# A change to a kernel

A Trainium2 kernel in raw Bass. Each change is traced through the code before it is run; then its result is given, and at the end why.

## The inputs

The reference program's inputs, by name, type and shape:

~~~text
x: float32 [1250, 512]
src: int32 [41250]
dst: int32 [41250]
L0_gnn_W1_l: float32 [512, 512]
L0_gnn_b1: float32 [512]
L0_gnn_W1_r: float32 [512, 512]
L0_gnn_W2_l: float32 [512, 512]
L0_gnn_b2: float32 [512]
L0_gnn_W2_r: float32 [512, 512]
L0_ffn_router_w1: float32 [128, 512]
L0_ffn_router_b1: float32 [128]
L0_ffn_router_w2: float32 [8, 128]
L0_ffn_router_b2: float32 [8]
L0_ffn_norm_s_w: float32 [512]
L0_ffn_norm_s_b: float32 [512]
L0_ffn_norm_t_w: float32 [512]
L0_ffn_norm_t_b: float32 [512]
L0_ffn_sp_in_w: float32 [4, 1536, 512]
L0_ffn_sp_in_b: float32 [4, 1536]
L0_ffn_sp_out_w: float32 [4, 512, 512]
L0_ffn_sp_out_b: float32 [4, 512]
L0_ffn_tq_w: float32 [4, 512, 512]
L0_ffn_tq_b: float32 [4, 512]
L0_ffn_tk_w: float32 [4, 512, 512]
L0_ffn_tk_b: float32 [4, 512]
L0_ffn_tv_w: float32 [4, 512, 512]
L0_ffn_tv_b: float32 [4, 512]
L0_ffn_tp_w: float32 [4, 512, 512]
L0_ffn_tp_b: float32 [4, 512]
L0_ffn_cross_in_w: float32 [1536, 512]
L0_ffn_cross_in_b: float32 [1536]
L0_ffn_cross_out_w: float32 [512, 512]
L0_ffn_cross_out_b: float32 [512]
L0_ffn_norm_mlp_w: float32 [512]
L0_ffn_norm_mlp_b: float32 [512]
L0_ffn_mlp_w1: float32 [2048, 512]
L0_ffn_mlp_b1: float32 [2048]
L0_ffn_mlp_w2: float32 [512, 2048]
L0_ffn_mlp_b2: float32 [512]
~~~

## The kernel

This version passes the check below. Parts that the changes do not touch are left out, as marked.

~~~python
from collections import namedtuple
from contextlib import ExitStack
import concourse.bass as bass
from concourse import mybir
F32 = mybir.dt.float32
F32R = mybir.dt.float32r
BF16 = mybir.dt.bfloat16
I32 = mybir.dt.int32
ALU = mybir.AluOpType
ACT = mybir.ActivationFunctionType
AX = mybir.AxisListType
ds = bass.ds
T, D, H, HD, NEXP = 1250, 512, 8, 64, 4
P = 125
NT = T // P
KC = D // 128
E = 41250
EC = E // P
EQ, EJ = 110, 3
EG = 4
NG = -(-EC // EG)
EP = EG * NG
WD = 20
WK = WD * NT
TA = T + WD
# ... lines 26 to 28 left out
BANK = 512
# ... lines 30 to 32 left out
DCH = [(0, 418), (418, 416), (834, 416)]
NPC = len(DCH) * KC
# ... lines 35 to 51 left out
def Sems(make, prefix, names):
    names = names.split()
    return namedtuple(prefix, names)(*[make(f"{prefix}_{n}") for n in names])
class Chain:
    def __init__(self, eng, sem, base=0):
        self.eng, self.sem, self.base, self.n = eng, sem, base, 0
    def __call__(self, ins):
        self.n += 1
        ins.then_inc(self.sem, 1)
        self.eng.wait_ge(self.sem, self.base + self.n)
class Attn:
    def __init__(self, turn, causal):
        self.turn, self.causal = turn, causal
        self.S = NT // 2 if causal else NT
# ... lines 66 to 72 left out
        self.cum = [sum(len(r) for r in self.runs[:k]) for k in range(self.S + 1)]
# ... lines 74 to 83 left out
    def parts(self, n):
# ... lines 85 to 88 left out
        at = P * (big + 1)
        at += at % 2
        if at < 2 * BANK < at + P * (small + 1) and P * (small + 1) <= BANK:
            at = 2 * BANK
        return [(big, 0, big + 1, 0), (small, at, small + 1, big + 1)]
    def runs_of(self, k):
        found = []
        for bank, (j0, count) in enumerate(self.spans):
            for part, (_, _, blocks, first) in enumerate(self.parts(k)):
                lo, hi = max(j0, first), min(j0 + count, first + blocks)
                if lo < hi:
                    found.append((bank, part, lo, hi))
# ... lines 101 to 105 left out
    def run(self, n, bank):
        upto = sum(1 for r in self.runs[n % self.S] if r[0] <= bank)
# ... lines 108 to 121 left out
    def chunks(self, m):
        found = []
        for at, (pair, offset, count) in enumerate(self.pairs_of(m)):
            for c in range(count):
                s = 1 if self.causal and c == count - 1 else 0
                found.append((c, offset + 252 * c + 126 * s, 252 * at + 126 * s, 252 - 126 * s, c == 0, c == count - 1))
# ... lines 128 to 152 left out
def gnn_ffn_program(nc, x, src, dst, weights, qkv_bias, out_bias, row_bias, ln_cols, mlp_b1,
                    router_w1, router_w2, router_b1, router_b2, out):
    with ExitStack() as ctx:
        def sb(name, shape, dt=F32):
            return ctx.enter_context(nc.sbuf_tensor(name, shape, dt))
        def sem(name):
            return ctx.enter_context(nc.semaphore(name))
        F = sb("F", [128, 22872])
# ... lines 161 to 185 left out
        ps = ctx.enter_context(nc.psum_tensor("ps", [128, 8, BANK], F32))
# ... lines 187 to 192 left out
        AT = F[:, 0:NT * TA].rearrange("p (h d) -> p h d", h=NT)
        RW = rows(F[:, 12700:17820])
        ZT = cols(F[:, 17872:22872])
        XA = rows(F[:, 0:5120])
        e_base = 12700
        def eview(off, n, parts=P):
            return F[0:parts, e_base + off:e_base + off + n]
# ... lines 200 to 212 left out
        lowest = tb[0:P, 764:764 + NG]
        first_d = tb[0:1, 848:848 + NG].bitcast(I32)
        key_b = tb[0:P, 932:932 + EP].bitcast(BF16).rearrange("p (g c u) -> p g c u", c=EG, u=2)
        lo_b = (tb[0:P, 1264:1264 + (EG - EA) * NG].bitcast(BF16)
                .rearrange("p (g c u) -> p g c u", c=EG - EA, u=2))
        top = tb[0:1, 1430:1432]
        highest, ten = eview(2546, NG, P), eview(2630, NG, P)
        spans, above = eview(2714, NG, 1), eview(2800, NG - 8, 1)
        z_base = 17872
        def zview(off, r, g, c):
            return (F[0:P, z_base + off:z_base + off + r * g * c // 2].bitcast(BF16)
                    .rearrange("p (r g c) -> p r g c", r=r, g=g))
        oh_key = zview(0, RING, EG, WK)
        oh_lo = zview(RING * EG * WK // 2, RING, EG, 128)
        sq_lo = zview(RING * EG * (WK + 128) // 2, 2, EA, 128)
        QK = F[:, 0:10000].rearrange("p (j m t) -> p j m t", j=2, m=KC)
        V = rows(F[:, 10000:15120])
        XR = cols(F[:, 10000:15000])
        PW = F[:, 15120:17872].rearrange("p (b t) -> p b t", b=2)
        PB = PW[:, :, 0:T]
        ACC = rows(F[:, 0:5120])
        XL = rows(F[:, 4880:10000])
        YL = V
        w1r = w_raw[:, 0, :]
        w2r = F[:, 17820:17828]
        y_sum = brow[0:P, :]
        RT = cols(F[:, 12700:17700])
# ... lines 240 to 245 stand in the diff
        rsum = TB[0:P, 2, 0:4 * NT].rearrange("p (a n) -> p a n", a=2)
        rinv = TB[0:P, 2, 4 * NT:6 * NT]
        ngm = TB[0:P, 2, 64:68]
        comb = [TB[0:HD, b, 0:504] for b in range(2)]
        X0 = (cols(R[:, 0:5000]), cols(R[:, 5000:10000]))
        X1 = (cols(R[:, 10000:15000]), cols(R[:, 15000:20000]))
        Y = (rows(R[:, 10000:15120]), rows(R[:, 15120:20240]))
        AS = [[R[0:P, 20240 + 1250 * p + 625 * h:20240 + 1250 * p + 625 * h + 625]
               .rearrange("p (c d) -> p c d", c=5) for h in range(2)] for p in range(2)]
        HB = 12096
        AC = [R[0:P, 20240 + 418 * i:20658 + 418 * i] for i in range(5)]
        QSH = [R[:, HB:HB + 1250], R[:, HB + 1250:HB + 2500]]
        QSL = [R[:, HB + 2500:HB + 3750], R[:, HB + 3750:HB + 5000]]
        KS = [R[:, HB + 5000:HB + 6250], R[:, HB + 6250:HB + 7500]]
        VS = [R[0:P, HB + 7500 + 1280 * b:HB + 8780 + 1280 * b].rearrange("p (c n) -> p c n", c=NT) for b in range(2)]
        KT = R[:, HB + 10060:HB + 10374]
        K_CUTS = [slice(lo, min(lo + 314, T)) for lo in range(0, T, 314)]
        ident_r = R[0:P, HB + 10374:HB + 10374 + P + 1]
        mask_r = R[0:P, HB + 10500:HB + 10500 + P + 2]
# ... lines 265 to 272 left out
        def probs(K, m, p, offset, width):
            at = (2 * p + m % 2) * K.W + offset
            return R[0:P, at:at + width]
        def probs_run(K, n, p, part, lo, hi):
            m, (i, _, _, first) = K.group_of(n), K.parts(n)[part]
            offset, count = [(o, c) for pair, o, c in K.pairs_of(m) if not K.causal or pair == i // 2][0]
            return (probs(K, m, p, offset, 252 * count).rearrange("p (c s t) -> p c s t", s=2, t=P + 1)
                    [:, lo - first:hi - first, i % 2, 0:P])
        deg_d = nc.dram_tensor("deg_d", [NT, P], F32, kind="Internal").ap()
        mm_d = nc.dram_tensor("mm_d", [2, EC], F32, kind="Internal").ap()
        x1_d = nc.dram_tensor("x1_d", [NT, P, D], F32, kind="Internal").ap()
        zt_d = nc.dram_tensor("zt_d", [128, KC, T], F32, kind="Internal").ap()
        xt_d = nc.dram_tensor("xt_d", [128, KC, T], F32, kind="Internal").ap()
        qc_d = nc.dram_tensor("qc_d", [128, KC, T], F32, kind="Internal").ap()
        def passes(eng):
            widest = eng.value_load(flags[0:1, 1:2], min_val=0, max_val=T - 1)
            return eng.snap((widest * 205) >> 12)
        const_ok, small_in, w_split, w_used = (sem(n) for n in ("const_ok", "small_in", "w_split", "w_used"))
        w_in = [sem("w_in0"), sem("w_in1")]
        ln_names = "var std nrm tr ev lk"
# ... lines 293 to 299 stand in the diff
        pj = {n: Sems(sem, "prod_" + n, names) for n, names in
              dict(g="ps a v", qk="a", v="ps v", u="a v t", uc="ps v", m1="a v t", m2="ps a v").items()}
        A = Sems(sem, "att", "qin0 qin1 cut scores negmax exp tr hi lo pv inv ihi ilo bc bot post norm lk")
        KS_, KT_, KC_ = Attn(0, False), Attn(1, True), Attn(2, False)
        KT_.after(KS_)
        KC_.after(KT_)
        ag = [Sems(sem, f"agg{n}", "hi lo pe cnt dv") for n in range(2)]
        e = Sems(sem, "edge", "in_ lk tr mm mmd mmi base flags ev")
        key_ready, lo_sq, lo_ready, oh_used, at_zero, at_added = (
            sem(n) for n in ("key_ready", "lo_sq", "lo_ready", "oh_used", "at_zero", "at_added"))
        far = Sems(sem, "far", "lk ready used added")
        at_done = sem("at_done")
        r = Sems(sem, "router", "in_ sums tr col h he l i lk")
        bcol_in = [sem(f"bcol_in{i}") for i in range(4)]
        ocol_in = [sem(f"ocol_in{i}") for i in range(2)]
        row_in, row_free, xr_in, qc_st, qc_in, zt_in, x1_st, fin, out_st, biasq, mask_ok, ysum, xa_in, x_sum, xl_in, zt_st, held = (
            sem(n) for n in ("row_in", "row_free", "xr_in", "qc_st", "qc_in", "zt_in", "x1_st", "fin", "out_st",
                             "biasq", "mask_ok", "ysum", "xa_in", "x_sum", "xl_in", "zt_st", "held"))
        unit_ok, acc_ok = sem("unit_ok"), sem("acc_ok")
        def inverse_part(K, part):
            i0, i1, views = spread_views(K)[part]
# ... lines 321 to 325 left out
        def _(eng):
            def load_units(unit, count, dram):
                for j in range(count):
# ... lines 329 to 341 left out
                        for half in range(2):
                            for j, t in ((0, QSL), (1, KS)):
                                eng.dma_start(t[b][64 * half:64 * half + 64, :].bitcast(F32),
                                              QK[64 * b:64 * b + 64, j, hp, :]
                                              ).then_inc((A.qin0, A.qin1)[b], 16)
            eng.dma_start(s_i, src.rearrange("(q r) -> q r", q=EQ)).then_inc(e.in_, 16)
            eng.dma_start(d_i, dst.rearrange("(q r) -> q r", q=EQ)).then_inc(e.in_, 16)
            for n, (lo, hi) in enumerate(X_LOADS):
                eng.dma_start(XA[0:P, lo:hi, :], x[lo:hi, :, :].rearrange("i p f -> p i f")).then_inc(x_in[n], 16)
            eng.dma_start(lncol[:], ln_cols[:, 0:6, :]).then_inc(small_in, 16)
            eng.dma_start(b1g, ln_cols[:, 6, :]).then_inc(small_in, 16)
            eng.dma_start(b1col[:], mlp_b1).then_inc(small_in, 16)
            eng.dma_start(rt[:, 0:1], router_b1).then_inc(small_in, 16)
            eng.dma_start(rt[0:1, 8:16], router_b2).then_inc(small_in, 16)
            eng.wait_ge(e.mm, 2)
            eng.dma_start(mm_d.rearrange("m (q j) -> q m j", j=EJ), mm2.rearrange("q (m j) -> q m j", m=2)
                          ).then_inc(e.mmd, 16)
            eng.wait_ge(e.mmd, 16)
            for m in range(2):
# ... lines 361 to 367 stand in the diff
                          allow_slow_non_contiguous=True).then_inc(deg.mem, 16)
            eng.wait_ge(deg.mem, 32)
            eng.wait_ge(sp["h"].lo, NPC)
            for i in range(NT):
                eng.dma_start(x_again[i], x[i, :, :]).then_inc(xa_in, 16)
            eng.wait_ge(w_split, 30)
            eng.dma_start(w1r, router_w1).then_inc(r.in_, 16)
            eng.dma_start(w2r, router_w2).then_inc(r.in_, 16)
            with eng.Fori(0, NT) as i:
                eng.wait_ge(ysum, i + 1)
                eng.dma_start(x1_d[ds(i, 1), :, :].rearrange("a p f -> p (a f)"),
                              RW[0:P, ds(i, 1), :].rearrange("p a f -> p (a f)")).then_inc(x1_st, 16)
            eng.wait_ge(x1_st, 16 * NT)
            eng.wait_ge(r.i, 2)
            e_s = eng.value_load(idx_i[0:1, 0:1], min_val=0, max_val=NEXP - 1)
            load_units(UNIT["qs"], 2, e_s * 16 + S0)
            e_t = eng.value_load(idx_i[0:1, 1:2], min_val=0, max_val=NEXP - 1)
            eng.dma_start(bcol[:], qkv_bias[ds(e_s, 1), :, :].rearrange("a p c -> p (a c)")).then_inc(bcol_in[0], 16)
            eng.dma_start(ocol[:], out_bias[ds(e_s, 1), :, :].rearrange("a p c -> p (a c)")).then_inc(ocol_in[0], 16)
# ... lines 387 to 441 left out
        def _(eng):
# ... lines 443 to 450 left out
            for t, step, count in ((iota_b, 1, WK), (rt[0:1, 16:20], -1, 4)):
                eng.iota(t, pattern=[[step, count]], base=4 if step < 0 else 0, channel_multiplier=0,
# ... lines 453 to 457 left out
            eng.memset(F[0:P, 5120:NT * TA], 0.0).then_inc(at_zero, 1)
            eng.memset(ones_sq, 1.0).then_inc(at_zero, 1)
            def hi_part(to, a):
                return eng.tensor_tensor(to, a, zero[0:to.shape[0], :].to_broadcast(list(to.shape)), ALU.add)
# ... lines 462 to 478 left out
            def spread(K, hp):
                q = K.pairs0 + hp
                eng.wait_ge(A.inv, q + 1)
                if hp:
                    eng.wait_ge(A.bc, 3 * q)
                for part in range(2):
                    hi, lo, value = inverse_part(K, part)
                    eng.tensor_tensor(hi, value, zero[0:P, :].unsqueeze(2).unsqueeze(3).to_broadcast(list(hi.shape)),
                                      ALU.add).then_inc(A.ihi, 1)
                    eng.wait_ge(A.ihi, 2 * q + part + 1)
                    eng.tensor_tensor(lo, value, hi.bitcast(F32), ALU.subtract).then_inc(A.ilo, 1)
            def unit_r():
                eng.wait_ge(x1_st, 16 * NT)
                hi_part(ident_r[:, 0:P], ident[0:P, 0:P]).then_inc(unit_ok, 1)
                eng.tensor_tensor(ident_r[:, P:P + 1], zero[0:P, :], zero[0:P, :], ALU.add).then_inc(unit_ok, 1)
# ... lines 494 to 500 left out
            def residual_rows():
# ... lines 502 to 504 left out
                for i in range(NT):
# ... lines 506 to 509 left out
                    eng.tensor_tensor(y, y, brow[0:P, :], ALU.add).then_inc(y_ready, 1)
# ... lines 511 to 514 left out
            def cut_heads(K):
                for hp in range(H // 2):
                    for b in range(2):
# ... lines 518 to 523 left out
                        for part, sl in enumerate(K_CUTS):
                            keys, top_ = KS[b][64:128, sl], KT[64:128, 0:sl.stop - sl.start]
                            eng.tensor_tensor(top_, keys.bitcast(F32), zero[64:128, :].to_broadcast(list(top_.shape)),
                                              ALU.add).then_inc(A.cut, 1)
                            eng.wait_ge(A.cut, n0 + 2 + 2 * part)
                            eng.tensor_tensor(keys, keys.bitcast(F32), top_.bitcast(F32), ALU.subtract
                                              ).then_inc(A.cut, 1)
                            eng.wait_ge(A.cut, n0 + 3 + 2 * part)
# ... lines 532 to 539 left out
                        eng.sem_inc(held, 1)
                        eng.wait_ge(pj["v"].v, NT * (K.turn + 1))
                        vh = V[0:P, :, 128 * hp + 64 * b:128 * hp + 64 * b + 64]
                        eng.tensor_copy(VS[b][:, :, 0:64], vh).then_inc(A.cut, 1)
                        eng.wait_ge(A.cut, n0 + 12)
                        eng.sem_inc(held, 1)
                        eng.tensor_tensor(VS[b][:, :, 64:128], vh, VS[b][:, :, 0:64].bitcast(F32), ALU.subtract
                                          ).then_inc(A.cut, 1)
                    if hp:
                        if hp == 1:
                            eng.wait_ge(w_used, UNIT[("us", "ut", "uc")[K.turn]])
                        spread(K, hp - 1)
                u = UNIT[("us", "ut", "uc")[K.turn]]
                cut_units(u, u + ahead(K))
                if K.turn == 2:
                    residual_rows()
                eng.wait_ge(A.bc, 3 * (K.pairs0 + H // 2))
            eng.wait_ge(const_ok, 12)
            cut_units(0, 4)
# ... lines 559 to 565 stand in the diff
                eng.wait_ge(pj["g"].v, G1N + NT + i + 1)
                eng.sem_inc(held, 1)
                rw = RW[0:P, i, :]
                eng.tensor_tensor(rw, rw, x_again[i], ALU.add).then_inc(x_sum, 1)
            cut_units(UNIT["qs"], UNIT["us"])
            unit_r()
            cut_heads(KS_)
            cut_units(UNIT["us"] + ahead(KS_), UNIT["ut"])
            cut_heads(KT_)
            cut_units(UNIT["ut"] + ahead(KT_), UNIT["uc"])
            cut_heads(KC_)
            cut_units(UNIT["uc"] + ahead(KC_), UNIT["mlp"])
            for i in range(NT):
                tk = slice(P * i, P * i + P)
                eng.wait_ge(ln3.ev, i + 3)
                eng.tensor_tensor(X0[0][:, :, tk], ZT[:, :, tk], zero[:, :].unsqueeze(2).to_broadcast([128, KC, P]),
                                  ALU.add).then_inc(sp["m"].hi, 1)
            with eng.Fori(0, 2 * NQ) as q:
                for s in range(4):
                    cut_unit(q * 4 + (UNIT["mlp"] + s), s)
        @block.tensor
        def _(eng):
# ... lines 588 to 599 left out
            def product_cols(J, unit, X, free, n0=0, k_ready=None, k0=0, last=None, rows=None, tiles=None):
                for m in range(4):
                    eng.wait_ge(w_split, 2 * (unit + m) + 2)
                    if not isinstance(n0, int) or n0 + m >= 2:
                        eng.wait_ge(free, n0 + m - 1)
# ... lines 605 to 608 left out
                    def part(k, lo, n):
                        wk = slice(128 * k, 128 * k + 128)
                        return three(flat(m % 2)[:, lo:lo + n], w_hi[:, m, wk], w_lo[:, m, wk],
                                     X[0][:, k, lo:lo + n], X[1][:, k, lo:lo + n], k == 0, k == KC - 1)
                    if m == 0 and k_ready is not None:
                        for k in range(KC):
                            eng.wait_ge(k_ready, k0 + k + 1)
                            for lo, n in CHUNKS:
                                ins = part(k, lo, n)
                    else:
                        for lo, n in CHUNKS:
                            if m == 0 and tiles is not None:
                                eng.wait_ge(tiles, -(-(lo + n) // P))
                            for k in range(KC):
                                ins = part(k, lo, n)
                    ins.then_inc(w_used, 1)
            def product_part(J, i, k, unit, X, free, n0=0, ready=None, k0=0):
                if k == 0 and (not isinstance(n0, int) or n0 + i >= 2):
                    eng.wait_ge(free, n0 + i - 1)
# ... lines 628 to 632 left out
                ins = three(ps[0:P, 6 + i % 2, :], X[0][:, k, tk], X[1][:, k, tk],
# ... lines 634 to 641 left out
            def product_tile(J, i, unit, X, free, n0=0, ready=None, k0=0):
                for k in range(KC):
                    product_part(J, i, k, unit, X, free, n0, ready, k0)
            def product_rows(J, unit, X, free, n0=0, ready=None, k0=0, again=False, evicted=None,
                             chunks=None, held_at=()):
                for lo, hi in BLOCKS:
                    for k in range(KC):
                        if k == 0 and chunks is not None:
                            eng.wait_ge(chunks, KC * sum(1 for at, n in DCH if at < P * hi))
# ... lines 651 to 654 left out
                        for i in range(lo, hi):
                            tk = slice(P * i, P * i + P)
                            if k == 0 and i >= 8:
                                eng.wait_ge(free, n0 + i - 7)
                            elif k == 0 and again:
                                eng.wait_ge(free, n0 - NT + (i + 9 if i < 2 else i + 1))
                            if k == 0 and i in (2, 5) and evicted is not None:
                                eng.wait_ge(evicted[0], evicted[1] - (1 if i == 2 else 0))
                            for tile, came, count in held_at:
                                if k == 0 and i == tile:
                                    eng.wait_ge(came, count)
                            ins = three(ps[0:P, bank_of(i), :], X[0][:, k, tk], X[1][:, k, tk],
# ... lines 667 to 673 left out
            def piece(n, k):
                m, (lo, count) = n // len(DCH), DCH[n % len(DCH)]
                if k == 0:
                    eng.wait_ge(w_split, 2 * (UNIT["g1r"] + m) + 2)
                    eng.wait_ge(pj["g"].v, NT + n - 1)
                wk = slice(128 * k, 128 * k + 128)
                ins = three(ps[:, pair_bank(n), 0:count], w_hi[:, m, wk], w_lo[:, m, wk],
                            X0[0][:, k, lo:lo + count], X0[1][:, k, lo:lo + count], k == 0, k == KC - 1)
                if k == KC - 1:
                    ins.then_inc(pj["g"].ps, 1)
                    if n % len(DCH) == len(DCH) - 1:
                        eng.wait_ge(pj["g"].ps, NT + n + 1)
                        eng.sem_inc(w_used, 1)
            def gather_cols(nlo):
                A = ag[0]
                for c, (lo, n) in enumerate(DCH):
                    for k in range(NT):
                        s = NT * c + k
                        eng.wait_ge(A.hi, s + 1)
                        to = [ps[:, (4 * c + m) % 8, 0:n] for m in range(KC)]
# ... lines 694 to 700 stand in the diff
                            for m in range(KC):
                                eng.matmul(to[m], Y[0][0:P, k, feats[m]], AC[4][:, 0:n], start=False, stop=False)
                        for m in range(KC):
# ... lines 704 to 714 stand in the diff
                eng.wait_ge(key_ready, g + 1)
                if g >= 4:
                    eng.wait_ge(at_added, g - 3)
                for c in range(EG):
                    ins = eng.matmul(ps[:, g % 4, 0:WK], oh_lo[:, g % RING, c, :], oh_key[:, g % RING, c, :],
                                     start=(c == 0), stop=(c == EG - 1))
                ins.then_inc(oh_used, 1)
            def far_groups(extra):
                done = eng.alloc_register("far_done")
                eng.reg_mov(done, 0)
                with eng.If(extra > 0):
                    with eng.Fori(0, extra):
                        with eng.Fori(0, NG):
                            now = eng.snap(done)
                            eng.wait_ge(far.ready, now + 1)
                            for c in range(EG):
                                ins = eng.matmul(ps[:, 0, 0:WK], oh_lo[:, 0, c, :], oh_key[:, 0, c, :],
                                                 start=(c == 0), stop=(c == EG - 1))
                            ins.then_inc(far.used, 1)
                            eng.reg_add(done, done, 1)
            def aggregate(nlo):
                L, A = ln2, ag[1]
                def sums(i, b):
                    eng.wait_ge(A.dv, i + 1)
# ... lines 739 to 758 left out
            def scores(K, n):
# ... lines 760 to 762 left out
                free = -1
                b = h % 2
                for i, first, blocks, _ in K.parts(n):
# ... lines 766 to 769 left out
                    at = first
                    while at < end:
                        bank = at // BANK
                        to = min(end, BANK * bank + BANK)
                        if bank > free:
                            free = bank
                            if n >= 2:
                                eng.wait_ge(A.lo, K.run(n - 2, bank))
                        keys = KS[b][:, at - first:to - first]
                        piece = flat(n % 2)[0:P, at:to]
# ... lines 780 to 782 left out
                        if diagonal:
                            d = max(at, d0)
# ... lines 785 to 787 left out
                        at = to
                ins.then_inc(A.scores, 1)
            def turn_probs(K, n):
                eng.wait_ge(A.exp, K.super(n))
                for bank, (j0, count) in enumerate(K.spans):
                    for j in range(j0, j0 + count):
# ... lines 794 to 825 left out
            def attend(K):
# ... lines 827 to 830 left out
                for n in range(K.N + 2):
# ... lines 832 to 841 left out
                    elif h and k == 1:
                        values(K, 3 * h - 1, 0, 6)
                    elif k in (2, 3) and n < K.N:
                        values(K, 3 * h, 6 * (k - 2), 6 * (k - 2) + 6)
                    elif k == 4:
# ... lines 847 to 864 left out
            for g in range(NG):
# ... lines 866 to 870 left out
                done = [(g + d - KC * NT) * KC * NPC // (NG - 1 - KC * NT) for d in range(2)]
# ... lines 872 to 877 left out
            product_rows(pj["g"], UNIT["g2l"], X0, pj["g"].v, n0=G1N, chunks=sp["h"].lo,
                         held_at=[(i, ag[0].dv, NPC - 3 + i - 2) for i in range(2, 6)])
# ... lines 880 to 935 left out
        def _(eng):
# ... lines 937 to 944 left out
            def cut_hi(S, get, X, affine):
                for k in range(KC):
                    if affine:
                        eng.wait_ge(S.val, k + 1)
                    eng.activation(X[0][:, k, :], get(k), ACT.Copy).then_inc(S.hi, 1)
# ... lines 950 to 954 left out
            def attend(K):
                def exponentials(n):
# ... lines 957 to 960 left out
                    for part, (i, at, blocks, first) in enumerate(K.parts(n)):
                        u = NT * (h % 2) + i
                        ins = eng.activation(PW[0:P, n % 2, P * first:P * first + P * blocks],
                                             flat(n % 2)[0:P, at:at + P * blocks], ACT.Exp,
                                             bias=ngm[0:P, 2 * (n % 2) + part:2 * (n % 2) + part + 1],
                                             accum_out=rsum[:, h // 2 % 2, u:u + 1])
                    ins.then_inc(A.exp, 1)
                def probs_hi(n):
# ... lines 969 to 971 left out
                    for bank, part, lo, hi in K.runs[n % K.S]:
                        j0 = K.spans[bank][0]
                        eng.wait_ge(A.tr, K.bank(n, bank))
                        eng.activation(probs_run(K, n, 0, part, lo, hi),
# ... lines 976 to 984 left out
                for n in range(K.N + 2):
# ... lines 986 to 991 left out
                    if n == K.ends:
                        q = K.pairs0 + H // 2 - 1
                        eng.wait_ge(A.inv, q + 1)
                        eng.wait_ge(A.bc, 3 * q)
                        for part in range(2):
                            hi, _, value = inverse_part(K, part)
# ... lines 998 to 1009 left out
            def rows_hi(J, n0, first_i=0, end_i=NT, at=bank_of):
                for i in range(first_i, end_i):
                    eng.wait_ge(J.ps, n0 + i + 1)
                    eng.activation(Y[0][0:P, i, :], ps[0:P, at(i), :], ACT.Copy).then_inc(J.a, 1)
            def aggregate():
                A, L = ag[1], ln2
                def half(i, h):
                    if i < NT:
                        eng.wait_ge(A.pe, 2 * i + h + 1)
                        eng.activation(AS[0][h], AT[0:P, 5 * h:5 * h + 5, P * i:P * i + P], ACT.Copy).then_inc(A.hi, 1)
# ... lines 1020 to 1051 left out
            for g in range(NG):
                if g + 1 < NG:
# ... lines 1054 to 1058 left out
            eng.wait_ge(at_added, NG)
            eng.wait_ge(at_done, 1)
            G = ag[0]
            def rectified(q):
                (lo, n), m = DCH[q // KC], q % KC
                eng.wait_ge(G.cnt, q + 1)
                eng.activation(X0[0][:, m, lo:lo + n], total[q % 3][:, 0:n], ACT.Relu).then_inc(sp["h"].hi, 1)
            for c, (lo, n) in enumerate(DCH):
                for k in range(NT):
# ... lines 1068 to 1070 left out
                    eng.activation(AC[s % 4][:, 0:n], AT[0:P, k, lo:lo + n], ACT.Copy).then_inc(G.hi, 1)
# ... lines 1072 to 1087 left out
            def cut_out(S, K, X=X1):
                eng.wait_ge(A.norm, 3 * (K.pairs0 + H // 2))
                cut_hi(S, lambda k: ZT[:, k, :], X, False)
            def out_hi(J, n0, X=X0):
                for m in range(4):
                    eng.wait_ge(J.v, n0 + m + 1)
                    eng.activation(X[0][:, m, :], PB[:, m % 2, :], ACT.Copy).then_inc(J.a, 1)
# ... lines 1095 to 1138 left out
        def _(eng):
            for s, n in ((ln0.tr, 2), (ln0.ev, 2), (ln2.tr, 2), (ln2.ev, 2), (ln3.tr, 2),
                         (ln3.ev, 2), (ag[1].pe, 2), (ag[1].dv, 2)):
                eng.sem_inc(s, n)
            link = Chain(eng, e.lk)
            eng.wait_ge(e.in_, 32)
            eng.tensor_copy(s_f, s_i).then_inc(e.lk, 1)
            eng.tensor_copy(d_f, d_i).then_inc(e.lk, 1)
            link.n = 2
            eng.wait_ge(e.lk, 2)
            link(eng.tensor_scalar(h_f, s_f, float(P), None, ALU.is_ge))
            for j in range(2, NT):
                link(eng.scalar_tensor_tensor(out=h_f, in0=s_f, scalar=float(P * j), in1=h_f, op0=ALU.is_ge, op1=ALU.add))
            link(eng.scalar_tensor_tensor(out=l_f, in0=h_f, scalar=float(P), in1=s_f, op0=ALU.mult, op1=ALU.subtract))
            eng.scalar_tensor_tensor(out=k_f, in0=d_f, scalar=float(NT), in1=h_f, op0=ALU.mult, op1=ALU.add
                                     ).then_inc(e.mm, 1)
            d3 = d_f.rearrange("q (j p) -> q j p", j=EJ)
            link(eng.tensor_reduce(out=mm2[:, 0:3], in_=d3, op=ALU.min, axis=AX.X))
            eng.tensor_reduce(out=mm2[:, 3:6], in_=d3, op=ALU.max, axis=AX.X).then_inc(e.mm, 1)
# ... lines 1158 to 1162 left out
            c = Chain(eng, ln0.lk)
            for i in range(NT + 1):
# ... lines 1165 to 1169 left out
                if i:
                    b = (i - 1) % 2
                    eng.wait_ge(ln0.std, i)
                    c(eng.reciprocal(sd[0:P, b, 1:2], sd[0:P, b, 0:1]))
# ... lines 1174 to 1179 left out
            link(eng.tensor_reduce(out=lowest, in_=four[:, 0, :, :], op=ALU.min, axis=AX.X))
            link(eng.tensor_reduce(out=highest, in_=four[:, 1, :, :], op=ALU.max, axis=AX.X))
            link(eng.tensor_scalar(ten, lowest, float(NT), None, ALU.mult))
            key4 = keyT.rearrange("p (g c) -> p g c", c=EG)
            link(eng.tensor_tensor(key4, key4, ten.unsqueeze(2).to_broadcast([P, NG, EG]), ALU.subtract))
# ... lines 1185 to 1190 left out
            link(eng.tensor_reduce(out=top[:, 1:2], in_=spans, op=ALU.max, axis=AX.X))
            link(eng.tensor_tensor(above, highest[0:1, 0:NG - 8], lowest[0:1, 8:NG], ALU.is_ge))
            link(eng.tensor_reduce(out=top[:, 0:1], in_=above, op=ALU.max, axis=AX.X))
            eng.tensor_scalar(flags[:, 0:1], top[:, 0:1], 1.0, None, ALU.mult).then_inc(e.flags, 1)
            eng.tensor_scalar(flags[:, 1:2], top[:, 1:2], 1.0, None, ALU.mult).then_inc(e.flags, 1)
            def cut_lo(S, get, X):
                for k in range(KC):
                    eng.wait_ge(S.hi, k + 1)
                    eng.tensor_tensor(X[1][:, k, :], get(k), X[0][:, k, :].bitcast(F32), ALU.subtract).then_inc(S.lo, 1)
            def cut_affine(S, w, b, X, stored=False):
                for k in range(KC):
# ... lines 1202 to 1205 left out
                    eng.tensor_scalar(PB[:, k % 2, :], ZT[:, k, :], lncol[:, w, k:k + 1], lncol[:, b, k:k + 1],
                                      ALU.mult, ALU.add).then_inc(S.val, 1)
                    if k:
                        lo_affine(S, X, k - 1)
                lo_affine(S, X, KC - 1)
            def lo_affine(S, X, k):
                eng.wait_ge(S.hi, k + 1)
                eng.tensor_tensor(X[1][:, k, :], PB[:, k % 2, :], X[0][:, k, :].bitcast(F32), ALU.subtract
# ... lines 1214 to 1216 left out
            def rows_lo(J, a0, first_i=0, end_i=NT, at=bank_of):
                for i in range(first_i, end_i):
                    eng.wait_ge(J.a, a0 + i + 1)
                    eng.tensor_tensor(Y[1][0:P, i, :], ps[0:P, at(i), :], Y[0][0:P, i, :].bitcast(F32), ALU.subtract
                                      ).then_inc(J.v, 1)
            def row_bias(J, dst_, n0, i, at=bank_of):
                eng.wait_ge(J.ps, n0 + i + 1)
                eng.tensor_tensor(dst_[0:P, i, :], ps[0:P, at(i), :], brow[0:P, :], ALU.add).then_inc(J.v, 1)
# ... lines 1225 to 1230 left out
            def aggregate(nlo):
                A, L = ag[1], ln2
                def stage_lo(i):
                    with eng.If(nlo > 0):
                        for h in range(2):
                            eng.wait_ge(A.hi, 2 * i + h + 1)
                            eng.tensor_tensor(AS[1][h], AT[0:P, 5 * h:5 * h + 5, ds(i * P, P)], AS[0][h].bitcast(F32),
                                              ALU.subtract).then_inc(A.lo, 1)
                def residual(i):
# ... lines 1240 to 1242 left out
                    eng.scalar_tensor_tensor(out=rw, in0=ps[0:P, b, :], scalar=rcnt[0:P, i, :], in1=rw,
                                             op0=ALU.mult, op1=ALU.add).then_inc(A.dv, 1)
                    eng.wait_ge(A.dv, i + 3)
                    c(eng.bn_stats(stats[0:P, b, :], rw))
                    eng.bn_aggr(mr1[0:P, i, :], stats[0:P, b, :]).then_inc(L.var, 1)
                def first_norm(i):
# ... lines 1249 to 1252 left out
                    c(eng.reciprocal(mr1[0:P, i, 1:2], sd[0:P, b, 0:1]))
# ... lines 1254 to 1257 left out
                    if i:
                        if i >= 2:
                            eng.wait_ge(r.sums, i - 1)
                        eng.tensor_tensor(y_sum, TB[0:P, 0, :] if i == 1 else y_sum, y, ALU.add).then_inc(r.sums, 1)
                def second_norm(i):
                    b = i % 2
                    eng.wait_ge(L.std, 2 * i + 2)
                    c(eng.reciprocal(mv[0:P, b, 1:2], sd[0:P, b, 1:2]))
# ... lines 1266 to 1268 left out
                c = Chain(eng, L.lk)
# ... lines 1270 to 1279 left out
            def one_hots(g):
                if g >= RING:
                    eng.wait_ge(oh_used, g - RING + 1)
                def pairs(iota, n, count):
                    return iota.rearrange("p (c u) -> p c u", u=2).unsqueeze(1).to_broadcast([P, count, n // 2, 2])
# ... lines 1285 to 1291 left out
            def add_group(g):
                d0 = eng.value_load(first_d[0:1, g:g + 1], min_val=0, max_val=T - 1)
                eng.wait_ge(oh_used, g + 1)
                if g:
                    eng.wait_ge(at_added, g)
                to = AT[0:P, :, ds(d0, WD)]
                eng.tensor_tensor(to, ps[0:P, g % 4, 0:WK].rearrange("p (d h) -> p h d", h=NT), to, ALU.add
                                  ).then_inc(at_added, 1)
            def far_groups(extra):
# ... lines 1301 to 1303 left out
                with eng.If(extra > 0):
                    with eng.Fori(0, extra):
                        n = eng.snap(links)
                        eng.tensor_scalar(keyT, keyT, float(WK), None, ALU.subtract).then_inc(far.lk, 1)
                        eng.wait_ge(far.lk, n + 1)
                        eng.tensor_scalar(lowest, lowest, float(WD), float(T), ALU.add, ALU.min).then_inc(far.lk, 1)
                        eng.wait_ge(far.lk, n + 2)
                        eng.tensor_scalar(first_d, lowest[0:1, :], 1.0, None, ALU.mult).then_inc(far.lk, 1)
                        eng.wait_ge(far.lk, n + 3)
                        eng.reg_add(links, links, 3)
                        with eng.Fori(0, NG) as g:
                            now = eng.snap(done)
                            d0 = eng.value_load(first_d[0:1, ds(g, 1)], min_val=0, max_val=T)
                            for c in range(EG):
                                eng.tensor_scalar(oh_lo[:, 0, c, :], iota_b[:, 0:128], loT[:, ds(g * EG + c, 1)], 0.0,
                                                  ALU.add, ALU.is_equal)
# ... lines 1320 to 1323 left out
                            to = AT[0:P, :, ds(d0, WD)]
                            eng.tensor_tensor(to, ps[0:P, 0, 0:WK].rearrange("p (d h) -> p h d", h=NT), to, ALU.add
# ... lines 1326 to 1332 left out
            def ends(n):
                return KC * NT + -(-(KC * n + KC) * (NG - 1 - KC * NT) // (KC * NPC)) - 1
            def plus_bias(n):
                m, (lo, count) = n // len(DCH), DCH[n % len(DCH)]
# ... lines 1337 to 1339 left out
                eng.tensor_scalar(RT[:, m, lo:lo + count], ps[:, pair_bank(n), 0:count], b1g[:, m:m + 1], None,
                                  ALU.add).then_inc(pj["g"].v, 1)
            pieces = 0
            for g in range(NG + LAG):
                if g < NG:
# ... lines 1345 to 1348 left out
                if g % KC == 2 and 0 <= i < NT:
                    rows_lo(pj["g"], 0, i, i + 1, pair_bank)
                while pieces < NPC and ends(pieces) < g - 1:
                    plus_bias(pieces)
                    pieces += 1
            while pieces < NPC:
                plus_bias(pieces)
                pieces += 1
            eng.wait_ge(pj["g"].v, G1N)
            eng.wait_ge(at_added, NG)
            eng.wait_ge(e.flags, 2)
            nlo = eng.value_load(flags[0:1, 0:1], min_val=0, max_val=1)
            far_groups(passes(eng))
            G = ag[0]
            def remainder(s):
                (lo, n), k = DCH[s // NT], s % NT
                with eng.If(nlo > 0):
                    eng.wait_ge(G.hi, s + 1)
                    if s:
# ... lines 1368 to 1389 stand in the diff
            def plus_own(q):
                (lo, n), m = DCH[q // KC], q % KC
                eng.wait_ge(G.dv, q + 1)
                if q >= 3:
                    eng.wait_ge(sp["h"].lo, q - 2)
                eng.tensor_tensor(total[q % 3][:, 0:n], scaled[q % 2][:, 0:n], RT[:, m, lo:lo + n], ALU.add
                                  ).then_inc(G.cnt, 1)
            def rectified_lo(q):
                (lo, n), m = DCH[q // KC], q % KC
                eng.wait_ge(sp["h"].hi, q + 1)
                eng.scalar_tensor_tensor(out=X0[1][:, m, lo:lo + n], in0=total[q % 3][:, 0:n], scalar=0.0,
                                         in1=X0[0][:, m, lo:lo + n].bitcast(F32), op0=ALU.max, op1=ALU.subtract
                                         ).then_inc(sp["h"].lo, 1)
            def means(c):
                for q in range(KC * c, KC * c + KC + 2):
                    if q < KC * c + KC:
                        mean(q)
                    if KC * c < q <= KC * c + KC:
                        plus_own(q - 1)
                    if q >= KC * c + 2:
                        if c < len(DCH) - 1:
                            remainder(NT * c + NT + q - KC * c - 1)
# ... lines 1412 to 1426 stand in the diff
            eng.wait_ge(deg.mem, 32)
            aggregate(nlo)
            eng.wait_ge(r.l, 1)
            link = Chain(eng, r.lk)
            link(eng.tensor_tensor(rt[0:1, 24:32], ps[0:1, 5, 16:24], rt[0:1, 8:16], ALU.add))
            for j in range(2):
                lg = rt[0:1, 24 + 4 * j:28 + 4 * j]
                link(eng.tensor_reduce(out=rt[0:1, 32:33], in_=lg, op=ALU.max, axis=AX.X))
                link(eng.scalar_tensor_tensor(out=rt[0:1, 36:40], in0=lg, scalar=rt[0:1, 32:33], in1=rt[0:1, 16:20],
                                              op0=ALU.is_equal, op1=ALU.mult))
                link(eng.tensor_reduce(out=rt[0:1, 33:34], in_=rt[0:1, 36:40], op=ALU.max, axis=AX.X))
                eng.tensor_scalar(idx_i[0:1, j:j + 1], rt[0:1, 33:34], -1.0, 4.0, ALU.mult, ALU.add).then_inc(r.i, 1)
            def scaled_bias(n, came):
                eng.wait_ge(came, 16)
                eng.tensor_scalar(bcol_q[:], bcol[:, 0:4], SCALE, None, ALU.mult).then_inc(biasq, 1)
            def attend(K):
                def greatest(n):
                    eng.wait_ge(A.scores, K.super(n))
                    for part, (_, at, blocks, _) in enumerate(K.parts(n)):
                        ins = eng.tensor_reduce(out=ngm[0:P, 2 * (n % 2) + part:2 * (n % 2) + part + 1],
                                                in_=flat(n % 2)[0:P, at:at + P * blocks], op=ALU.max, axis=AX.X,
                                                negate=True)
                    ins.then_inc(A.negmax, 1)
                def probs_lo(n):
                    for bank, part, lo, hi in K.runs[n % K.S]:
                        j0 = K.spans[bank][0]
                        eng.wait_ge(A.hi, K.run(n, bank))
                        eng.tensor_tensor(probs_run(K, n, 1, part, lo, hi),
                                          ps[0:P, 3 * (n % 2) + bank, P * (lo - j0):P * (hi - j0)]
                                          .rearrange("p (c t) -> p c t", c=hi - lo),
                                          probs_run(K, n, 0, part, lo, hi).bitcast(F32), ALU.subtract).then_inc(A.lo, 1)
                def output(m):
# ... lines 1459 to 1463 left out
                    for at, (pair, _, _) in enumerate(K.pairs_of(m)):
                        o = (ZT[64 * b:64 * b + 64, h // 2, 2 * P * pair:2 * P * pair + 2 * P]
                             .rearrange("p (s t) -> p s t", s=2))
                        halves = [a.rearrange("p (s t) -> p s t", s=2)[:, :, 0:P]
                                  for a in (ps[0:HD, pair_bank(m), 252 * at:252 * at + 252],
                                            comb[m % 2][:, 252 * at:252 * at + 252])]
                        ins = eng.tensor_tensor(o, halves[0], halves[1], ALU.add)
                    ins.then_inc(A.post, 1)
                def inverses(pair):
# ... lines 1473 to 1476 left out
                    eng.reciprocal(rinv, rsum[:, pair % 2, :]).then_inc(A.inv, 1)
                def inverses_lo(pair):
                    for part in range(2):
                        eng.wait_ge(A.ihi, 2 * (K.pairs0 + pair) + part + 1)
                        hi, lo, value = inverse_part(K, part)
# ... lines 1482 to 1507 left out
            def out_val(J, unit, n0, residual=False, X=X0):
                for m in range(4):
                    eng.wait_ge(w_used, unit + m + 1)
                    if residual:
                        ins = eng.scalar_tensor_tensor(out=PB[:, m % 2, :], in0=flat(m % 2)[:, 0:T],
                                                       scalar=ocol[:, m:m + 1], in1=XR[:, m, :], op0=ALU.add, op1=ALU.add)
                    else:
                        ins = eng.tensor_scalar(PB[:, m % 2, :], flat(m % 2)[:, 0:T], ocol[:, m:m + 1], None, ALU.add)
                    ins.then_inc(J.v, 1)
                    eng.wait_ge(J.a, n0 + m + 1)
                    eng.tensor_tensor(X[1][:, m, :], PB[:, m % 2, :], X[0][:, m, :].bitcast(F32), ALU.subtract
# ... lines 1519 to 1525 left out
            link = Chain(eng, A.lk)
# ... lines 1527 to 1529 left out
            out_val(pj["u"], UNIT["us"], 0, X=X1)
# ... lines 1531 to 1545 left out
            c = Chain(eng, ln3.lk)
            def attended(i):
# ... lines 1548 to 1550 left out
                eng.tensor_tensor(y, ps[0:P, 6 + i % 2, :], y, ALU.add).then_inc(J.v, 1)
                eng.wait_ge(J.v, i + 1)
                stat(ln3, i % 2, y, c)
            def normed(i):
                b = i % 2
                eng.wait_ge(ln3.std, i + 1)
                c(eng.reciprocal(sd[0:P, b, 1:2], sd[0:P, b, 0:1]))
# ... lines 1558 to 1572 left out
            for i in range(NT):
                if i == NT - 1:
                    eng.wait_ge(acc_ok, 1)
                eng.tensor_tensor(ACC[0:P, i, :], YL[0:P, i, :], XL[0:P, i, :], ALU.add).then_inc(acc_ok, 1)
            eng.wait_ge(acc_ok, NT)
            eng.wait_ge(row_in, 16 * 6)
            for i in range(NT):
                eng.tensor_tensor(ACC[0:P, i, :], ACC[0:P, i, :], brow[0:P, :], ALU.add).then_inc(pj["m2"].a, 1)
            eng.wait_ge(pj["m2"].a, NT)
            def mlp(q):
# ... lines 1583 to 1591 left out
                for i in range(NT):
                    eng.wait_ge(J2.ps, NT * q + i + 1)
                    ins = eng.tensor_tensor(ACC[0:P, i, :], ps[0:P, bank_of(i), :], ACC[0:P, i, :], ALU.add)
# ... lines 1595 to 1608 left out
            for i in range(NT):
                eng.wait_ge(J2.ps, NT * q + i + 1)
                eng.tensor_tensor(ACC[0:P, i, :], ps[0:P, bank_of(i), :], ACC[0:P, i, :], ALU.add).then_inc(fin, 1)
                eng.wait_ge(fin, i + 1)
                eng.sem_inc(J2.v, 1)
def kernel(**inputs):
# ... lines 1615 to 1641 left out
    data = {
# ... lines 1643 to 1649 left out
        "ln_cols": np.stack([by_cols(f[n]) for n in ("norm_s_w", "norm_s_b", "norm_t_w", "norm_t_b",
                                                     "norm_mlp_w", "norm_mlp_b")]
                            + [by_cols(a["L0_gnn_b1"])], axis=1),
# ... lines 1653 to 1668 left out
~~~

## The check

Each version is built for the chip and then run in the instruction-level simulator with its race detector on. The run must end, and the outputs must be finite and agree with the reference within bounds. A version can fail by a data race, a semaphore race, a deadlock, NaN or inf, wrong values, a read of memory that it has not written, or a refusal by the build. The simulator fills memory that was never written with NaN and refuses most reads of bytes that still belong to an earlier tile. The race detector takes semaphore waits and drains, with what follows from them, as order. Queue order serves between TensorE's matmuls and transposes, except in the row-tile case below; on another engine it does not order a compute instruction's write after an earlier compute instruction's read, whatever the distance. It also counts as data races, when nothing orders them, two engines on one PSUM bank and 32-partition quadrant, reads included; two matmuls from different row tiles of one tiling mode into one bank and quadrant; and two Pool instructions in which different Q7 cores both read or both write the same 16 partitions, the cores being counted from each operand's start partition. A wait on an engine's compute instruction covers its earlier compute instructions. Most reads of SBUF or PSUM bytes last written under another tensor's name are refused, padding included.

## Change 1, to the kernel above

~~~diff
--- before.py
+++ after.py
@@ -240,6 +240,7 @@
         ones_sq = F[0:P, 17700:17828]
         SA = F[0:P, 17872:19122]
         RB = F[:, 19122:20372]
+        part_sums = F[0:P, 20372:22462]
         scaled = [F[:, 20372 + 418 * i:20790 + 418 * i] for i in range(2)]
         total = [F[:, 21208 + 418 * i:21626 + 418 * i] for i in range(3)]
         x_again = [F[0:P, 17872 + 512 * i:18384 + 512 * i] for i in range(NT - 1)] + [TB[0:P, 0, :]]
@@ -293,7 +294,7 @@
         ln0, ln2, ln3 = (Sems(sem, n, ln_names) for n in ("lnx", "lnz", "lnm"))
         y_norm, y_ready = sem("y_norm"), sem("y_ready")
         x_in = [sem(f"x_in{i}") for i in range(3)]
-        deg = Sems(sem, "deg", "sum ps inv mem")
+        deg = Sems(sem, "deg", "lk sum ps free inv mem")
         sp = {n: Sems(sem, "cut_" + n, names) for n, names in
               dict(x="hi lo", h="hi lo", s="val hi lo", os="hi lo", t="val hi lo st0 st1", ot="hi lo", oc="hi lo",
                    m="hi lo").items()}
@@ -361,7 +362,7 @@
                 eng.dma_start(dbc[:, m, 0:EC], mm_d[m:m + 1, :].to_broadcast([P, EC])).then_inc(e.mmi, 16)
             load_row(0, ROWB["g2"])
             load_units(0, 16, G0)
-            eng.wait_ge(deg.inv, 6)
+            eng.wait_ge(deg.inv, 3)
             eng.dma_start(deg_d.rearrange("i p -> (i p)").unsqueeze(0), RB[0:1, :]).then_inc(deg.mem, 16)
             eng.wait_ge(deg.mem, 16)
             eng.dma_start(rcnt[0:P, :, 0], deg_d.rearrange("i p -> p i"),
@@ -559,7 +560,7 @@
             eng.wait_ge(ln0.tr, NT + 2)
             eng.memset(F[0:P, 0:5120], 0.0).then_inc(at_zero, 1)
             cut_units(4, 8)
-            eng.wait_ge(at_added, NG)
+            eng.wait_ge(deg.sum, 3)
             cut_units(8, UNIT["qs"])
             eng.wait_ge(xa_in, 16 * NT)
             for i in range(NT):
@@ -694,7 +695,11 @@
                         feats = [slice(128 * m, 128 * m + 128) for m in range(KC)]
                         for m in range(KC):
                             if k == 0 and c:
-                                eng.wait_ge(*((deg.inv, (3, 3, 5, 1)[m]) if c == 1 else (A.dv, m + 1)))
+                                if c == 2:
+                                    eng.wait_ge(A.dv, m + 1)
+                                    eng.wait_ge(deg.free, 3)
+                                elif m >= 2:
+                                    eng.wait_ge(deg.free, 4 - m)
                             eng.matmul(to[m], Y[0][0:P, k, feats[m]], AC[s % 4][:, 0:n], start=(k == 0), stop=False)
                         with eng.If(nlo > 0):
                             eng.wait_ge(A.lo, s + 1)
@@ -704,11 +709,13 @@
                             ins = eng.matmul(to[m], Y[1][0:P, k, feats[m]], AC[s % 4][:, 0:n], start=False,
                                              stop=(k == NT - 1))
                         ins.then_inc(A.pe, 1)
-                        if c == 0 and k in (3, 6, 9):
-                            d = k // 3 - 1
+                        if (c, k) in ((0, 4), (0, 7), (1, 7)):
+                            d = ((0, 4), (0, 7), (1, 7)).index((c, k))
                             at, count = DCH[d]
                             eng.wait_ge(deg.sum, d + 1)
-                            eng.matmul(ps[:, (7, 4, 6)[d], 0:count], ones_sq, SA[:, at:at + count],
+                            if d == 2:
+                                eng.wait_ge(A.dv, 1)
+                            eng.matmul(ps[:, (7, 6, 0)[d], 0:count], ones_sq, SA[:, at:at + count],
                                        start=True, stop=True).then_inc(deg.ps, 1)
             def group(g):
                 eng.wait_ge(lo_ready, g + 1)
@@ -1368,22 +1375,29 @@
                         eng.wait_ge(G.pe, s)
                     eng.tensor_tensor(AC[4][:, 0:n], AT[0:P, k, lo:lo + n], AC[s % 4][:, 0:n].bitcast(F32), ALU.subtract
                                       ).then_inc(G.lo, 1)
+            sum_link = Chain(eng, deg.lk)
             def degrees(d):
                 lo, n = DCH[d]
-                eng.tensor_reduce(out=SA[:, lo:lo + n], in_=AT[0:P, :, lo:lo + n].rearrange("p h d -> p d h"),
-                                  op=ALU.add, axis=AX.X).then_inc(deg.sum, 1)
+                if d:
+                    eng.wait_ge(deg.sum, d)
+                part = part_sums[:, 0:5 * n].rearrange("p (h d) -> p h d", h=5)
+                sum_link(eng.tensor_tensor(part, AT[0:P, 0:5, lo:lo + n], AT[0:P, 5:10, lo:lo + n], ALU.add))
+                sum_link(eng.tensor_tensor(part[:, 0:2, :], part[:, 0:2, :], part[:, 2:4, :], ALU.add))
+                sum_link(eng.tensor_tensor(part[:, 0, :], part[:, 0, :], part[:, 1, :], ALU.add))
+                eng.tensor_tensor(SA[:, lo:lo + n], part[:, 0, :], part[:, 4, :], ALU.add).then_inc(deg.sum, 1)
+            def at_least_one(d):
+                lo, n = DCH[d]
+                eng.wait_ge(deg.ps, d + 1)
+                eng.tensor_scalar(RB[:, lo:lo + n], ps[:, (7, 6, 0)[d], 0:n], 1.0, None, ALU.max).then_inc(deg.free, 1)
             def inverse_degrees(d):
                 lo, n = DCH[d]
-                rb = RB[:, lo:lo + n]
-                eng.wait_ge(deg.ps, d + 1)
-                eng.tensor_scalar(rb, ps[:, (7, 4, 6)[d], 0:n], 1.0, None, ALU.max).then_inc(deg.inv, 1)
-                eng.wait_ge(deg.inv, 2 * d + 1)
-                eng.reciprocal(rb, rb).then_inc(deg.inv, 1)
+                eng.wait_ge(deg.free, d + 1)
+                eng.reciprocal(RB[:, lo:lo + n], RB[:, lo:lo + n]).then_inc(deg.inv, 1)
             def mean(q):
                 (lo, n), m = DCH[q // KC], q % KC
                 if m == 0:
                     eng.wait_ge(G.pe, NT * (q // KC) + NT)
-                    eng.wait_ge(deg.inv, 2 * (q // KC) + 2)
+                    eng.wait_ge(deg.inv, q // KC + 1)
                 if q >= 2:
                     eng.wait_ge(G.cnt, q - 1)
                 eng.tensor_tensor(scaled[q % 2][:, 0:n], ps[:, q % 8, 0:n], RB[:, lo:lo + n], ALU.mult).then_inc(G.dv, 1)
@@ -1412,15 +1426,25 @@
                         rectified_lo(q - 2)
             for s in range(NT):
                 remainder(s)
-                if s in (0, 2, 5):
-                    degrees((0, 2, 5).index(s))
-                if s in (4, 7, 9):
-                    inverse_degrees((4, 7, 9).index(s))
+                if s in (0, 3):
+                    degrees(s // 3)
+                if s == 5:
+                    at_least_one(0)
+                    inverse_degrees(0)
+                if s == 8:
+                    at_least_one(1)
+            degrees(2)
+            eng.wait_ge(deg.sum, len(DCH))
             for c in range(1, len(DCH)):
                 remainder(NT * c)
                 means(c - 1)
                 for k in range(KC + 1, NT):
                     remainder(NT * c + k)
+                    if c == 1 and k == 8:
+                        inverse_degrees(1)
+                        at_least_one(2)
+                if c == 1:
+                    inverse_degrees(2)
             means(len(DCH) - 1)
             rows_lo(pj["g"], NT)
             rows_bias(pj["g"], RW, G1N + NT, 1)
~~~

### Trace

1. The hunks in order.
 - H1: `part_sums = F[0:P, 20372:22462]`, 2090 = 5·418 columns. It aliases `scaled` (20372..21208) and `total` (21208..22462).
 - H2: `deg` gains the semaphores `lk` and `free`.
 - H3: the sync queue waits `deg.inv` 3 instead of 6.
 - H4: before `cut_units(8, ...)` Pool waits `deg.sum` 3 instead of `at_added` NG.
 - H5: TensorE at k == 0. For c == 1 only m 2 and 3 wait, on `deg.free` 2 and 1. For c == 2 the waits are `A.dv` m+1 and `deg.free` 3.
 - H6: degree matmuls move to (0,4), (0,7), (1,7) and to banks 7, 6, 0. The last also waits `A.dv` 1.
 - H7: `degrees` becomes four linked adds. `at_least_one` and `inverse_degrees` are split. `mean` waits `deg.inv` c+1.
 - H8: the VectorE schedule changes.

2. Adds and shapes. For d=0, n=418 and `part` is [125, 5, 418]. AT heads 0..4 plus 5..9 fill it. `part[:,0:2]+part[:,2:4]` then leaves rows 0, 1 and 4. Row 0+1, then +4, covers all ten heads. For n=416, 2080 columns are used. Everything is fp32 in SBUF starting at partition 0, so both inputs share a quadrant. The in-place outputs match their inputs element for element, and tensor_tensor has no 2-port mode. The sums are counts, so the regrouping does not change their values.

3. Is each read after write in `degrees` held? `sum_link` increments `deg.lk` and waits for its own count: 1,2,3 for d=0, then 4..6 and 7..9. The fourth add reads rows 0 and 4 behind the third link. Nothing else printed increments `deg.lk`.

4. Could the next call overwrite `part` while the fourth add reads it? `if d: eng.wait_ge(deg.sum, d)` precedes the first write. After d=2, `eng.wait_ge(deg.sum, len(DCH))` precedes `means(0)`, whose `scaled[0]` write lands on the same bytes. `total[0]` comes later still. The alias is protected in both directions.

5. Who held 20372..22462 before? The one-hot ring and perhaps `sq_lo`, from 17872 up, and `ZT` before them. VectorE has waited `at_added` NG, each `add_group` waited `oh_used` g+1, and the matmuls waited `lo_ready` and `key_ready`, which together follow the making of `oh_lo`. The end of the far path is in left-out lines. `SA` already starts at 17872, where the far one-hots sit, so any dependence there is not new. `x_again` later covers these bytes, but its DMAs wait `deg.mem` 32 and `sp["h"].lo` NPC.

6. First trips, c=0. VectorE runs remainder(0), then `degrees(0)`, giving sum=1. After remainder(3), `degrees(1)` gives sum=2. TensorE after s=4 waits sum 1 and writes bank 7, so ps=1. VectorE after remainder(5), which with nlo>0 needs `G.pe` 5, waits ps 1. TensorE has incremented pe for s=4 just before that matmul, so both advance. `at_least_one(0)` gives free=1 and the reciprocal gives inv=1. After s=7, sum 2 is already there, so bank 6 is written and ps=2. VectorE at s=8 reads it, free=2. With nlo=0 the remainders do no work and the same waits are met.

7. Banks 7 and 6 served `pair_bank` earlier, read by rows_hi, rows_lo and plus_bias. VectorE waits `pj["g"].v` G1N before any `degrees`, and rows_lo waits for ScalarE's read through `J.a`. TensorE's `deg.sum` wait therefore covers those reads.

8. The c=0 gather holds banks 0..3 open while the degree matmuls use 7 and 6. The Trainium skill's PSUM page says a first matmul clears written bits only in its own bank across the quadrants written, so the open groups keep their partial sums.

9. c=1, k=0 writes banks 4, 5, 6, 7. The waits on 4 and 5 are gone. Which read could still be running there? The old degree sum in bank 4 is gone. Earlier users precede the groups, and TensorE waited `A.hi` from ScalarE, which had waited `at_added` NG and `at_done`. Both reading engines are covered up to there. Bank 6 waits free 2, the read by `at_least_one(1)`. Bank 7 waits free 1, already implied by that. Neither needs work beyond VectorE's s=8.

10. After s=9 VectorE runs `degrees(2)`, sum=3, before remainder(10). It reads AT 834..1250, complete since `at_added` NG and the far groups. No printed write to AT falls between.

11. Then remainder(10) and `means(0)`. mean(0) needs `G.pe` 10 and inv 1, both available. remainder(11) needs pe 11, and TensorE's s=10 needs free 2 and the already issued lo 11. No cycle. `G.dv` becomes 1.

12. At (1,7) TensorE waits sum 3 and `A.dv` 1, so mean(0)'s read of bank 0 is done before `ones_sq` writes it. The c=1 groups sit in 4..7, untouched. VectorE's remainder(18) needs pe 18, incremented before the degree matmul. Then `inverse_degrees(1)` waits free 2, inv=2, and `at_least_one(2)` waits ps 3, free=3. TensorE's s=18 needs lo 19, which remainder(18) already gave. Progress holds.

13. After remainder(19), `inverse_degrees(2)` waits free 3 before its in-place reciprocal, inv=3. At c=2, k=0, bank 0 needs `A.dv` 1 and free 3, so the bank-0 degree read is finished. Banks 1..3 need dv 2..4 from means(0). Those precede k == 8, so no wait points forward.

14. mean(4) waits inv 2 and mean(8) waits inv 3, one reciprocal per chunk. Sync's inv 3 therefore covers all of `RB[0:1, :]`, whose chunks add up to 1250. The old 6 counted two increments per chunk.

15. Are the semaphores ambiguous? `deg.free`, `deg.inv`, `deg.sum` and `deg.lk` are raised only by VectorE, `deg.ps` only by TensorE. Between free 1 and 2 comes the wait in `inverse_degrees(0)`, between 2 and 3 that in `inverse_degrees(1)`. The printed names come to about 150 semaphores.

16. Pool's removed `at_added` NG wait: VectorE passes at_added NG before its `degrees`, so sum 3 implies it. Could delaying units 8 and up block anything that leads to sum 3? The gather uses no weights. Pieces use g1r, done before the gather; g2l comes after it. Sync may stall in `load_units(0, 16)` until Pool moves, but VectorE needs nothing from that stall to reach sum 3. The inside of load_units is left out, and the order of engines is otherwise unaltered. VectorE first waits `deg.mem` just before `aggregate`, after this.

17. Weighing. The riskiest new access is the degree sum in bank 0 between mean(0) and the c=2 gather. `eng.wait_ge(A.dv, 1)` closes it before and `eng.wait_ge(deg.free, 3)` after. The alias of `part_sums` with `scaled` is closed by the `deg.sum` waits. What remains is a left-out line that might count `deg.inv` the old way or use banks 4 and 5. The forecast is that the version will pass.

Verdict before the run: it passes the check (chance of passing: 90 in 100).

### Result

The version passed the check. It also gave the right result on a Trainium2 chip.

## Why change 1 passed

A near version failed with a data race:

~~~text
RaceCondition: Single-core race (core 0)
WRITE(F) without proper synchronization with prior op READ(F) which is DVE instruction #349, but this WRITE is only synchronized with DVE instructions through #348.
Prior Instruction I-19267 : DVE TensorTensor wait:S[deg_lk]>=3 out=[dt.float32@F_set+17872:[[22872, 125], [1, 418]]] in=[dt.float32@F_set+20372:[[22872, 125], [1, 418]], dt.float32@F_set+22044:[[22872, 125], [1, 418]]] op=AluOpType.add  update:S[deg_sum]++1
[cut]
~~~

From that version to this one:

~~~diff
--- before.py
+++ after.py
@@ -1379,4 +1379,6 @@
             def degrees(d):
                 lo, n = DCH[d]
+                if d:
+                    eng.wait_ge(deg.sum, d)
                 part = part_sums[:, 0:5 * n].rearrange("p (h d) -> p h d", h=5)
                 sum_link(eng.tensor_tensor(part, AT[0:P, 0:5, lo:lo + n], AT[0:P, 5:10, lo:lo + n], ALU.add))
@@ -1433,4 +1435,5 @@
                     at_least_one(1)
             degrees(2)
+            eng.wait_ge(deg.sum, len(DCH))
             for c in range(1, len(DCH)):
                 remainder(NT * c)
~~~

`part_sums` is one scratch area, used for all three degree chunks and then again by `scaled` and `total`. The last add of each `degrees(d)` reads it and raises only `deg.sum`. `sum_link` waits for the three adds before it, so VectorE can reach the next writer with that last read unordered.

Two lines close this: `if d: eng.wait_ge(deg.sum, d)` before the next chunk's first add, and `eng.wait_ge(deg.sum, len(DCH))` before `means(0)` writes `scaled[0]` from column 20372.

The near version lacks both. Its message names the read: F+20372 and F+22044, 418 wide, which are rows 0 and 4 of `part` for d=0 (20372 + 4·418 = 22044), behind `deg_lk>=3`. The unordered write is synchronized only through DVE #348, and the read is #349. The writer is cut off; likely it is the first add of `degrees(1)`. What removing only the second wait would do was not run.

The rule comes from the check and the message: outside TensorE, queue order does not order a compute instruction's write after an earlier compute instruction's read.

The moved degree matmuls hold too. Bank 0 lies between `eng.wait_ge(A.dv, 1)` and `eng.wait_ge(deg.free, 3)`, and bank 6 is released by `deg.free` 2. The chip run also gave the right result.

The trace in hindsight. Step 4 decided it: it quotes both waits that the near version lacks. Step 9 lists banks 4 to 7, and for banks 6 and 7, which step 7 gives to `pair_bank`, its reason is false: "Earlier users precede the groups". `rows_lo` and `plus_bias` run inside the `range(NG + LAG)` loop, among the groups. Step 7's cover holds for them: VectorE waits `pj["g"].v` G1N before `degrees(0)`, and TensorE waits `deg.sum` before c=1. Step 15's "about 150" recounts to 154 in the printed names. Steps 5, 7 and 16 rest partly on left-out lines: the far path's end, `pair_bank` and the inside of `load_units`. The pass settles, for this check, step 17's doubt about unseen uses of `deg.inv` or banks 4 and 5.

To carry over. When a scratch buffer is reused per chunk or aliased to a later buffer on one non-TensorE engine, check that a wait or an explicit drain orders the next writer after the last reader, since a chain over the earlier instructions stops one short.
